# Startup of the first batch: decay table loaded in two column halves with separate semaphores, the ScalarE deviation moved ahead of the weight folding, and the Exp table warm-up moved into the gap between the two fold steps

A Trainium2 kernel in raw Bass, reviewed for correctness before it was run.

## The reference

~~~python
import numpy as np
import jax
import jax.numpy as jnp
def _softmax(x, axis=-1):
    return jax.nn.softmax(x, axis=axis)
def _gelu(x):
    return jax.nn.gelu(x, approximate=True)
def _silu(x):
    return jax.nn.silu(x)
def _sigmoid(x):
    return jax.nn.sigmoid(x)
def _layernorm(x, axis=-1, eps=1e-05):
    m = jnp.mean(x, axis=axis, keepdims=True)
    v = jnp.var(x, axis=axis, keepdims=True)
    return (x - m) / jnp.sqrt(v + eps)
def _scatter_add(tgt, idx, src, axis=0):
    return tgt.at[idx].add(src)
def _segment_sum(src, seg, n):
    return jax.ops.segment_sum(src, seg, n)
kernel_name = 'mk_seq_preln_d1_jaxref_r8_ab4b14'
def setup_inputs(seed: int=0):
    np.random.seed(seed)
    _w = jnp.asarray
    def _L0_attn_setup():
        import jax, jax.numpy as jnp
        import numpy as np
        D_MODEL = 128
        N_HEADS = 16
        HEAD_DIM = D_MODEL // N_HEADS
        D_LATENT = 32
        LAMBDA_DECAY = 0.01
        TIME_STEP = 0.01
        CLAMP = 10000.0
        def _reference_tuple_inner(x, Wq, Wk, Wv, Wo, W_down_kv, W_up_k, W_up_v):
            B, S, _ = x.shape
            q = x @ Wq
            k = x @ Wk
            v = x @ Wv
            latent_kv = (k + v) @ W_down_kv
            k_rec = latent_kv @ W_up_k
            v_rec = latent_kv @ W_up_v
            def heads(t):
                return t.reshape(B, S, N_HEADS, HEAD_DIM).transpose(0, 2, 1, 3)
            qh, kh, vh = (heads(q), heads(k_rec), heads(v_rec))
            scale = 1.0 / (jnp.sqrt(jnp.float32(D_MODEL)) + 1e-08)
            scores = jnp.einsum('bhqd,bhkd->bhqk', qh, kh) * scale
            scores = jnp.clip(jnp.nan_to_num(scores, nan=-1000000000.0), -CLAMP, CLAMP)
            idx = jnp.arange(S, dtype=jnp.float32)
            decay = jnp.exp(-LAMBDA_DECAY * TIME_STEP * jnp.abs(idx[:, None] - idx[None, :]))
            scores = scores * decay[None, None, :, :]
            scores = jnp.clip(jnp.nan_to_num(scores, nan=-1000000000.0), -CLAMP, CLAMP)
            attn = jax.nn.softmax(scores, axis=-1)
            out = jnp.einsum('bhqk,bhkd->bhqd', attn, vh)
            out = out.transpose(0, 2, 1, 3).reshape(B, S, D_MODEL)
            return (out @ Wo, latent_kv)
        key = jax.random.key(seed)
        ks = jax.random.split(key, 8)
        B, S = (2, 256)
        def w(k, i, o):
            return jax.random.normal(k, (i, o), dtype=jnp.float32) * 0.02
        return {'x': jax.random.normal(ks[0], (B, S, D_MODEL), dtype=jnp.float32), 'Wq': w(ks[1], D_MODEL, D_MODEL), 'Wk': w(ks[2], D_MODEL, D_MODEL), 'Wv': w(ks[3], D_MODEL, D_MODEL), 'Wo': w(ks[4], D_MODEL, D_MODEL), 'W_down_kv': w(ks[5], D_MODEL, D_LATENT), 'W_up_k': w(ks[6], D_LATENT, D_MODEL), 'W_up_v': w(ks[7], D_LATENT, D_MODEL)}
    _L0_attn_in = _L0_attn_setup()
    def _L0_ffn_setup():
        import jax, jax.numpy as jnp
        import numpy as np
        FEATURES = 128
        D_IN = 128
        def fp8_gemm_optimized(x, input_scale, kernel, kernel_scale):
            s_in = input_scale[0]
            s_k = kernel_scale[0]
            x_q = (x.astype(jnp.float32) / s_in).astype(jnp.float8_e4m3fn)
            k_q = (kernel.astype(jnp.float32) / s_k).astype(jnp.float8_e4m3fn)
            y = jnp.dot(x_q.astype(jnp.float32), k_q.astype(jnp.float32), preferred_element_type=jnp.float32)
            return y * (s_in * s_k)
        key = jax.random.key(seed)
        kx, kk, kb = jax.random.split(key, 3)
        x = jax.random.normal(kx, (4, 1024, D_IN), dtype=jnp.float32)
        limit = np.sqrt(6.0 / (D_IN + FEATURES)).astype(np.float32)
        kernel = jax.random.uniform(kk, (D_IN, FEATURES), dtype=jnp.float32, minval=-limit, maxval=limit).astype(jnp.bfloat16)
        input_scale = jnp.ones((1,), dtype=jnp.float32)
        kernel_scale = jnp.ones((1,), dtype=jnp.float32)
        bias = jnp.zeros((FEATURES,), dtype=jnp.bfloat16)
        return {'x': x, 'kernel': kernel, 'input_scale': input_scale, 'kernel_scale': kernel_scale, 'bias': bias}
    _L0_ffn_in = _L0_ffn_setup()
    _d = {'L0_attn_x': _L0_attn_in['x'], 'L0_attn_Wq': _L0_attn_in['Wq'], 'L0_attn_Wk': _L0_attn_in['Wk'], 'L0_attn_Wv': _L0_attn_in['Wv'], 'L0_attn_Wo': _L0_attn_in['Wo'], 'L0_attn_W_down_kv': _L0_attn_in['W_down_kv'], 'L0_attn_W_up_k': _L0_attn_in['W_up_k'], 'L0_attn_W_up_v': _L0_attn_in['W_up_v'], 'L0_ffn_kernel': _L0_ffn_in['kernel'], 'L0_ffn_input_scale': _L0_ffn_in['input_scale'], 'L0_ffn_kernel_scale': _L0_ffn_in['kernel_scale'], 'L0_ffn_bias': _L0_ffn_in['bias']}
    _x0 = _d['L0_attn_x']
    _d['L0_attn_x'] = jax.random.normal(jax.random.fold_in(jax.random.key(seed), 1), (4, 1024, 128), dtype=_x0.dtype)
    del _x0
    return _d
def reference(L0_attn_x, L0_attn_Wq, L0_attn_Wk, L0_attn_Wv, L0_attn_Wo, L0_attn_W_down_kv, L0_attn_W_up_k, L0_attn_W_up_v, L0_ffn_kernel, L0_ffn_input_scale, L0_ffn_kernel_scale, L0_ffn_bias):
    def _L0_attn_ref(x, Wq, Wk, Wv, Wo, W_down_kv, W_up_k, W_up_v):
        import jax, jax.numpy as jnp
        import numpy as np
        D_MODEL = 128
        N_HEADS = 16
        HEAD_DIM = D_MODEL // N_HEADS
        D_LATENT = 32
        LAMBDA_DECAY = 0.01
        TIME_STEP = 0.01
        CLAMP = 10000.0
        def _reference_tuple_inner(x, Wq, Wk, Wv, Wo, W_down_kv, W_up_k, W_up_v):
            B, S, _ = x.shape
            q = x @ Wq
            k = x @ Wk
            v = x @ Wv
            latent_kv = (k + v) @ W_down_kv
            k_rec = latent_kv @ W_up_k
            v_rec = latent_kv @ W_up_v
            def heads(t):
                return t.reshape(B, S, N_HEADS, HEAD_DIM).transpose(0, 2, 1, 3)
            qh, kh, vh = (heads(q), heads(k_rec), heads(v_rec))
            scale = 1.0 / (jnp.sqrt(jnp.float32(D_MODEL)) + 1e-08)
            scores = jnp.einsum('bhqd,bhkd->bhqk', qh, kh) * scale
            scores = jnp.clip(jnp.nan_to_num(scores, nan=-1000000000.0), -CLAMP, CLAMP)
            idx = jnp.arange(S, dtype=jnp.float32)
            decay = jnp.exp(-LAMBDA_DECAY * TIME_STEP * jnp.abs(idx[:, None] - idx[None, :]))
            scores = scores * decay[None, None, :, :]
            scores = jnp.clip(jnp.nan_to_num(scores, nan=-1000000000.0), -CLAMP, CLAMP)
            attn = jax.nn.softmax(scores, axis=-1)
            out = jnp.einsum('bhqk,bhkd->bhqd', attn, vh)
            out = out.transpose(0, 2, 1, 3).reshape(B, S, D_MODEL)
            return (out @ Wo, latent_kv)
        return _reference_tuple_inner(x, Wq, Wk, Wv, Wo, W_down_kv, W_up_k, W_up_v)[0]
    def _L0_ffn_ref(x, kernel, input_scale, kernel_scale, bias):
        import jax, jax.numpy as jnp
        import numpy as np
        FEATURES = 128
        D_IN = 128
        def fp8_gemm_optimized(x, input_scale, kernel, kernel_scale):
            s_in = input_scale[0]
            s_k = kernel_scale[0]
            x_q = (x.astype(jnp.float32) / s_in).astype(jnp.float8_e4m3fn)
            k_q = (kernel.astype(jnp.float32) / s_k).astype(jnp.float8_e4m3fn)
            y = jnp.dot(x_q.astype(jnp.float32), k_q.astype(jnp.float32), preferred_element_type=jnp.float32)
            return y * (s_in * s_k)
        dtype = jnp.bfloat16
        x = x.astype(dtype)
        orig_shape = x.shape
        x2 = x.reshape(-1, x.shape[-1])
        y = fp8_gemm_optimized(x2, input_scale, kernel, kernel_scale)
        y = y.astype(dtype) + bias
        return y.reshape(orig_shape[:-1] + (FEATURES,))
    x = L0_attn_x
    x = x + _L0_attn_ref(_layernorm(x, axis=-1), L0_attn_Wq, L0_attn_Wk, L0_attn_Wv, L0_attn_Wo, L0_attn_W_down_kv, L0_attn_W_up_k, L0_attn_W_up_v)
    x = x + _L0_ffn_ref(_layernorm(x, axis=-1), L0_ffn_kernel, L0_ffn_input_scale, L0_ffn_kernel_scale, L0_ffn_bias)
    return x
_drawn_inputs = setup_inputs
def setup_inputs(seed=0):
    import zlib
    import numpy as np
    out = dict(_drawn_inputs(seed))
    spreads = {'L0_ffn_bias': (0.0, 0.268)}
    factors = {'L0_attn_Wq': 8.0,
     'L0_attn_Wk': 8.0,
     'L0_attn_Wv': 8.0,
     'L0_attn_Wo': 8.0,
     'L0_attn_W_down_kv': 8.0,
     'L0_attn_W_up_k': 8.0,
     'L0_attn_W_up_v': 8.0}
    for name, (base, spread) in spreads.items():
        noise = np.random.default_rng([zlib.crc32(name.encode()), seed]).standard_normal(out[name].shape)
        drawn = base * np.exp(spread * noise) if base else spread * noise
        out[name] = jnp.asarray(drawn.astype(out[name].dtype))
    for name, factor in factors.items():
        out[name] = (out[name] * factor).astype(out[name].dtype)
    return out
~~~

## The kernel before

This version passed the check below.

Parts that the change does not touch are left out, as marked.

~~~python
import concourse.bass as bass
from concourse import mybir
from contextlib import ExitStack
F32 = mybir.dt.float32
BF16 = mybir.dt.bfloat16
I32 = mybir.dt.int32
ALU = mybir.AluOpType
ACT = mybir.ActivationFunctionType
AX = mybir.AxisListType
B, S, D = 4, 1024, 128
H, HD = 16, 8
DL = 32
P = 128
NT = B * S // P
NB = S // P
HG = 4
G = H // HG
CH = 512
VW = HD + 1
SCALE = 1.0 / (float(D) ** 0.5 + 1e-8)
CLAMP = 10000.0
EPS = 1e-5
SCORE_BOUND = 40.0
VALUE_BOUND = 1e16
NORM_LIMIT = (SCORE_BOUND / SCALE) ** 2 / 1.02
PLUS, MINUS = range(2)
NEG, POS = range(2)
NAN_SCALE = 3.0e38 / (464.0 * 464.0)
TABLE = 2 * S - P
PARTS = 3
PRODUCTS = 8
STAGED = 4
STORED = 3
KL = S // 2
KP = S - 2 * P
KN = 2 * KP
# ... lines 37 to 39 left out
PIECES = ("early keys", "early queries", "late keys", "late queries")
FIRST_PIECES = ("early keys 0", "early queries", "early keys 1", "late keys", "late queries")
# ... lines 42 to 47 left out
RSQRT_MAGIC = float(0x5F3759DF)
UNITS = 2 * B
QUADS = UNITS * G * NB
SLOTS = 2 * QUADS
UNIT_QUADS = G * NB
STREAM = 2 * UNIT_QUADS
RING = 4
F32_GROUPS = 1
FIRST_ORDER = (0, 1, 2, 3, 4, 5, 6, 7)
ORDERS = [tuple(4 * ((_qh + _i) % 2) + _i // 2 for _i in range(NB)) for _qh in range(2)]
WORK, PV = 7, 6
# ... lines 59 to 70 left out
FIXED = [0]
for _s in range(SLOTS):
    FIXED.append(FIXED[-1] + (variant(_s // 2)[1] is not None))
FIRST_VALUES = 1
JOBS = [(FIRST_VALUES, "v", 0), (3, "v", 1), (5, "q", 1), (22, "n", 0)]
def is_shared(unit):
    return unit // 2 < B - 1
TAIL_ROWS = [28 if not is_shared(_u) else 34 if _u % 2 else 30 for _u in range(UNITS)]
TAIL_PRODUCTS = [30 if not is_shared(_u) else 36 if _u % 2 else 34 for _u in range(UNITS)]
# ... lines 80 to 91 left out
LOOPED_UNITS = 2 * B
JOB_ORDER = [(_k, _i) for _, _k, _i in JOBS] + [(_k, UNITS + _n) for _n in range(LOOPED_UNITS) for _k in ("proj", "xqT", "y")]
PE_SIDE = {_q: (_k, _i) for _q, _k, _i in JOBS}
DVE_SIDE = {_q + (_q > FIRST_VALUES): (_k, _i) for _q, _k, _i in JOBS}
def build(nc, x, wq, wkT, wvT, wo, wd, wuk, wuv, w8, s_in, s_k, bias, decay_rows, decay_table,
          const_cols, out, qt_dram, kt_dram, qp_dram, kp_dram):
    with ExitStack() as ctx:
        def sb(name, shape, dt=F32):
            return ctx.enter_context(nc.sbuf_tensor(name, shape, dt))
        def sem(name):
            return ctx.enter_context(nc.semaphore(name))
        X = sb("X", [P, 2, NB, D])
# ... lines 104 to 114 left out
        V = sb("V", [P, NT, H, VW])
        probs = sb("probs", [P, RING, HG, CH])
        decay = sb("decay", [P, 2, S])
        pv_out = sb("pv_out", [P, 2, CH])
        o_raw = sb("o_raw", [P, 2, CH])
# ... lines 120 to 122 left out
        OT = sb("OT", [P, 2, CH])
# ... lines 124 to 153 left out
        stats = sb("stats", [P, NB, 6])
        mv = sb("mv", [P, NB, 2])
        rs = sb("rs", [P, 3, NB])
        stats2 = sb("stats2", [P, 4, 6])
        mv2 = sb("mv2", [P, 4, 2])
        rs2 = sb("rs2", [P, 3, 4])
        tops = sb("tops", [P, 2, B])
        tops_T = sb("tops_T", [B, 2 * P])
        oks = sb("oks", [P, 8])
        ones = sb("ones", [P, 1])
        eps = sb("eps", [P, 1])
        flag = sb("flag", [1, 1], I32)
        gen = probs[:, :, :, :].rearrange("p r j n -> p (r j n)")
        g_clip, g_dec_s, g_p, g_pT_s = [gen[:, i * S:(i + 1) * S] for i in range(4)]
        g_otok = gen[:, 4 * S:5 * S]
        gen_k = Qs[:, :, :, :, :, :].rearrange("p g t h v n -> p (g t h v n)").bitcast(F32)
        g_table_s = gen_k[:, 0:TABLE]
        g_q, g_k = gen_k[0:HD, 2 * S:3 * S], gen_k[0:HD, 3 * S:4 * S]
        ps = ctx.enter_context(nc.psum_tensor("ps", [P, 8, CH], F32))
        ps_all = ps[:, :, :].rearrange("p b n -> p (b n)")
        work, pv = ps[:, WORK, :], ps[:, PV, :]
        work16 = work.bitcast(BF16)[:, 0:CH]
        x_in = [sem(f"x_in{b}") for b in range(B)]
        x_half = sem("x_half")
        w_in = sem("w_in")
        eye_in = sem("eye_in")
        fold_in = sem("fold_in")
        wq_in = sem("wq_in")
        decay_in = sem("decay_in")
        const_in = sem("const_in")
        late_in = sem("late_in")
        dve_step = sem("dve_step")
        pool_step = sem("pool_step")
        tiles_clear = sem("tiles_clear")
        fold_pe = sem("fold_pe")
        fold_act = sem("fold_act")
        v_ones = sem("v_ones")
        stats_ready = sem("stats_ready")
        var_ready = sem("var_ready")
        std_ready = sem("std_ready")
        xn_ready = [sem(f"xn_ready{h}") for h in range(2)]
        tr_ps = sem("tr_ps")
        xnT_ready = sem("xnT_ready")
        q_ps = sem("q_ps")
        k_ps = sem("k_ps")
        v_ps = sem("v_ps")
        q_sb = sem("q_sb")
        k_sb = sem("k_sb")
        v_sb = sem("v_sb")
        km0_ready = sem("km0_ready")
        q0_ready = sem("q0_ready")
        parts_ready = sem("parts_ready")
        parts_out = [sem(f"parts_out{v}") for v in range(2)]
        stage_in = [sem(f"stage_in{g}") for g in range(G)]
        stage_more = sem("stage_more")
# ... lines 209 to 258 left out
        LAST = UNITS - 1
        HALF = CH // 2
# ... lines 261 to 270 left out
        g_exp = sem("g_exp")
        g_tr = sem("g_tr")
        g_pT = sem("g_pT")
        g_o = sem("g_o")
        g_norm = sem("g_norm")
        g_otr = sem("g_otr")
        def emptied(kind, i):
            if kind in ("T", "q", "k", "v"):
                return {"T": xnT_ready, "q": q_sb, "k": k_sb, "v": v_sb}[kind], i + 1
            if kind in ("sp", "proj", "xqT", "y"):
                return {"sp": ot_ready, "proj": x1_ready, "xqT": xqT_ready, "y": y_ready}[kind], i + 1
            return {"turn": turned, "n": tops_ready, "flags": oks_ready, "flag": flag_ready}[kind], i + 1
        block = ctx.enter_context(nc.Block())
        def rows(unit):
            return slice(unit * CH, (unit + 1) * CH)
        @block.sync
        def _(sp):
            x_t = x.rearrange("(t p) d -> p t d", p=P)
            def load_x(b):
                sp.dma_start(X[:, b % 2, :, :], x_t[:, b * NB:(b + 1) * NB, :]).then_inc(x_in[b], 16)
            sp.dma_start(X[:, 0, 0:4, :], x_t[:, 0:4, :]).then_inc(x_half, 16)
            sp.dma_start(X[:, 0, 4:NB, :], x_t[:, 4:NB, :]).then_inc(x_in[0], 16)
            sp.dma_start(eye[:, :], const_cols[:, 0:P]).then_inc(eye_in, 16)
            sp.dma_start(wq_s[:, :], wq[:, :]).then_inc(wq_in, 16)
            sp.wait_ge(fold_in, 48)
            sp.dma_start(consts[:, :], const_cols[:, P:6 * P + 32 + HD + G]).then_inc(const_in, 16)
            sp.dma_start(decay[:, :, :].rearrange("p a n -> p (a n)"),
                         decay_rows.broadcast_to([P, 2 * S])).then_inc(decay_in, 16)
            sp.wait_ge(decay_in, 16)
            load_x(1)
            sp.dma_start(bias_s[:, :], bias.broadcast_to([P, D])).then_inc(late_in, 16)
            sp.dma_start(scales[:, 0:1], s_in.broadcast_to([P, 1])).then_inc(late_in, 16)
            sp.dma_start(scales[:, 1:2], s_k.broadcast_to([P, 1])).then_inc(late_in, 16)
            def store_keys(b, piece, to, at):
                n = to.stop - to.start
                sp.wait_ge(parts_ready, pieces_made(b, piece))
                for j in range(STORED):
                    rows = slice(PARTS * j, min(PARTS * j + PARTS, PRODUCTS))
                    sp.dma_start(kp_dram[b, :, rows, to], parts[:, 0, j:j + 1, at:at + n]
                                 .broadcast_to([P, rows.stop - rows.start, n])).then_inc(parts_out[0], 16)
            def store_queries(b, piece, qh):
                sp.wait_ge(parts_ready, pieces_made(b, piece))
                for j in range(STORED):
                    rows = slice(PARTS * j, min(PARTS * j + PARTS, PRODUCTS))
                    sp.dma_start(qp_dram[b, :, rows, qh * S:(qh + 1) * S],
                                 parts[:, 1, 0:rows.stop - rows.start, :]).then_inc(parts_out[1], 16)
            def load_keys(b, g, cols, count):
                for i in range(2):
                    heads = slice(32 * i + HD * g, 32 * i + HD * g + HD)
                    k_rows = kp_dram[b].rearrange("(t p) r n -> p r t n", t=2)[heads, :, :, :]
                    sp.dma_start(Ks[64 * i:64 * i + 64, g, :, cols],
                                 k_rows.rearrange("d r t n -> (d r) t n")[:, :, cols]).then_inc(count, 16)
            def load_queries(b, g, halves, count):
                cols = slice(halves.start * S, halves.stop * S)
                for i in range(2):
                    heads = slice(32 * i + HD * g, 32 * i + HD * g + HD)
                    q_rows = qp_dram[b].rearrange("(t p) r n -> p r t n", t=2)[heads, :, :, :]
                    sp.dma_start(Qs[64 * i:64 * i + 64, g, :, halves, :, :].rearrange("p t h v n -> p t (h v n)"),
                                 q_rows.rearrange("d r t n -> (d r) t n")[:, :, cols]).then_inc(count, 16)
            def stage(b, g):
                for which in range(2):
# ... lines 332 to 334 left out
            def store_qk(b):
                cols = slice(b * S, (b + 1) * S)
                sp.wait_ge(k_sb, 2 * b + 2)
                sp.dma_start(kt_dram[:, cols], kT[:, :]).then_inc(kt_out, 16)
                sp.wait_ge(q_sb, 2 * b + 2)
                sp.dma_start(qt_dram[:, cols], qT[:, :]).then_inc(qt_out, 16)
            def load_x1(unit):
                if unit >= 2:
# ... lines 343 to 442 left out
        def _(pool):
            steps = [0]
            def chain(ins):
                steps[0] += 1
                ins.then_inc(pool_step, 1)
                pool.wait_ge(pool_step, steps[0])
            nc.gpsimd.memset(V[:, :, :, HD:VW], 1.0).then_inc(v_ones, 1)
            def inverse_std(moments, r):
# ... lines 451 to 458 left out
            def normalise(b):
                pool.wait_ge(stats_ready, b + 1)
                inverse_std(mv, rs)
                for half in range(2):
                    tiles = slice(4 * half, 4 * half + 4)
                    x4 = X[:, b % 2, tiles, :]
                    mean = mv[:, tiles, 0:1].broadcast_to([P, 4, D])
                    istd = rs[:, 1, tiles].rearrange("p (t o) -> p t o", o=1).broadcast_to([P, 4, D])
                    chain(nc.gpsimd.tensor_tensor(x4, x4, mean, ALU.subtract))
                    nc.gpsimd.tensor_tensor(x4, x4, istd, ALU.mult).then_inc(xn_ready[half], 1)
            def decayed_keys(v, cols, at):
                n = cols.stop - cols.start
                chain(nc.gpsimd.tensor_tensor(rest[:, at:at + n], kT[:, cols], decay[:, 1 - v, cols], ALU.mult))
            def decayed_queries(qh):
                cols = slice(qh * CH, (qh + 1) * CH)
                q2 = qT[:, cols].rearrange("p (o n) -> p o n", o=1).broadcast_to([P, 2, CH])
                chain(nc.gpsimd.tensor_tensor(rest.rearrange("p (v n) -> p v n", v=2), q2, decay[:, :, cols], ALU.mult))
            def split(which, n, at):
                r = rest[:, 0:n]
# ... lines 478 to 481 left out
                chain(nc.gpsimd.tensor_tensor(to[2], r, to[1], ALU.subtract))
                pool.sem_inc(parts_ready, 1)
            def split_queries_of_first_group():
                r, q = rest, Q0.rearrange("p v n -> p (v n)")
# ... lines 486 to 489 left out
                chain(nc.gpsimd.tensor_tensor(to[2], r, to[1], ALU.subtract))
                pool.sem_inc(parts_ready, 1)
            def stored_before(b, which, more):
                pool.wait_ge(parts_out[which], 16 * STORED * (pieces_out(b, which) + more))
            def early_parts(b):
                pool.wait_ge(k_sb, 2 * b + 2)
                pool.wait_ge(n_ps, b)
                stored_before(b, 0, 0)
                decayed_keys(PLUS, slice(0, 2 * P), 0)
                decayed_keys(MINUS, slice(2 * P, S), 2 * P)
                split(0, S, 0)
                pool.wait_ge(q_sb, 2 * b + 1)
                stored_before(b, 1, 0)
                decayed_queries(0)
                split(1, S, 0)
            def late_keys(b):
                stored_before(b, 0, 1)
                decayed_keys(PLUS, slice(2 * P, KP), 0)
                split(0, KL, 0)
            def late_queries(b):
                pool.wait_ge(q_sb, 2 * b + 2)
                stored_before(b, 1, 1)
                decayed_queries(1)
                split(1, S, 0)
            def squares(b):
                nc.gpsimd.tensor_tensor(sq[:, 0, :], qT[:, :], qT[:, :], ALU.mult)
                nc.gpsimd.tensor_tensor(sq[:, 1, :], kT[:, :], kT[:, :], ALU.mult).then_inc(sq_ready, 1)
            def to_grid(unit):
                pool.wait_ge(magic_ready, unit + 1)
                chain(nc.gpsimd.tensor_tensor(xs[:, :], xs[:, :], magic[:, :], ALU.add))
                nc.gpsimd.tensor_tensor(xs[:, :], xs[:, :], magic[:, :], ALU.subtract).then_inc(rounded, 1)
            def rows_istd(unit):
                pool.wait_ge(moments_ready, unit + 1)
                inverse_std(mv2, rs2)
                pool.sem_inc(istd_ready, 1)
            def result(unit):
                own = X1[:, unit % 2, :]
                y3 = yb[:, :].rearrange("p (t d) -> p t d", d=D)
                pool.wait_ge(y_ready, unit + 1)
                chain(nc.gpsimd.tensor_tensor(y3, y3, bias_s[:, :].rearrange("p (o d) -> p o d", o=1)
                                              .broadcast_to([P, 4, D]), ALU.add))
                nc.gpsimd.tensor_tensor(own, own, yb[:, :], ALU.add).then_inc(res_ready, 1)
            pool.wait_ge(decay_in, 16)
            pool.wait_ge(k_sb, 1)
            decayed_keys(PLUS, slice(0, 2 * P), 0)
            decayed_keys(MINUS, slice(2 * P, CH), 2 * P)
            split(0, CH, 0)
            pool.wait_ge(q0_ready, 2)
            split_queries_of_first_group()
            pool.wait_ge(k_sb, 2)
            decayed_keys(MINUS, slice(CH, S), 0)
            split(0, CH, CH)
            late_keys(0)
            normalise(1)
            late_queries(0)
            squares(0)
            for b in range(B):
                if 0 < b < B - 1:
                    normalise(b + 1)
                if b > 0:
                    result(2 * b - 2)
                    rows_istd(2 * b - 1)
                    to_grid(2 * b - 1)
                if b < B - 1:
                    early_parts(b + 1)
                    if b > 0:
                        result(2 * b - 1)
                    late_keys(b + 1)
                    late_queries(b + 1)
                    squares(b + 1)
                else:
                    result(2 * b - 1)
                rows_istd(2 * b)
                to_grid(2 * b)
            result(UNITS - 2)
            pool.wait_ge(flag_ready, 1)
            general = pool.value_load(flag[0:1, 0:1], min_val=0, max_val=1)
            with pool.If(general > 0):
                for unit in range(UNITS, 2 * UNITS):
                    rows_istd(unit)
                    to_grid(unit)
                    result(unit)
            with pool.Else():
                pool.nop()
        @block.scalar
        def _(act):
            act.dma_start(wkT_s[:, :], wkT[:, :]).then_inc(w_in, 16)
            act.dma_start(wvT_s[:, :], wvT[:, :]).then_inc(w_in, 16)
            for dst, src in ((wd_s, wd), (wuk_s, wuk), (wuv_s, wuv)):
                act.dma_start(dst[:, :], src[:, :]).then_inc(fold_in, 16)
            def deviation(n, moments, r):
                act.wait_ge(var_ready, n + 1)
                nc.scalar.activation(r[:, 0, :], moments[:, :, 1], ACT.Sqrt, bias=eps[:, :]).then_inc(std_ready, 1)
            act.wait_ge(tiles_clear, 1)
            nc.scalar.activation(oks[:, 4:5], ones[:, :], ACT.Sqrt)
            act.wait_ge(fold_pe, 1)
            nc.scalar.copy(wdown_T[:, :], ps[0:DL, 7, 0:D]).then_inc(fold_act, 1)
            act.wait_ge(fold_pe, 2)
            nc.scalar.copy(wk_eff[:, :], ps[:, 6, 0:D]).then_inc(fold_act, 1)
            nc.scalar.copy(wv_eff[:, :], ps[:, 6, D:2 * D]).then_inc(fold_act, 1)
            deviation(0, mv, rs)
            nc.scalar.activation(oks[:, 4:5], ones[:, :], ACT.Exp, scale=SCALE)
            act.dma_start(wo_s[:, :], wo[:, :]).then_inc(late_in, 16)
            act.dma_start(w8_s[:, :], w8[:, :]).then_inc(late_in, 16)
            act.wait_ge(tr_ps, 1)
            nc.scalar.copy(xnT[:, 0:CH], ps[:, 4, :]).then_inc(xnT_ready, 1)
            act.wait_ge(km0_ready, 2)
            nc.scalar.copy(kT[:, 0:CH], ps[:, 5, :]).then_inc(k_sb, 1)
            act.wait_ge(tr_ps, 2)
            nc.scalar.copy(xnT[:, CH:S], ps[:, 7, :]).then_inc(xnT_ready, 1)
            act.wait_ge(q0_ready, 2)
            nc.scalar.copy(qT[:, 0:CH], ps[:, 6, :]).then_inc(q_sb, 1)
            def second_keys():
                act.wait_ge(km0_ready, 3)
                nc.scalar.copy(kT[:, CH:S], ps[:, 6, :]).then_inc(k_sb, 1)
            for s in range(SLOTS):
                quad, jp = divmod(s, 2)
                if jp == 0 and quad >= RING:
                    act.wait_ge(pv_done, quad - RING + 1)
                if variant(quad)[1] is None:
                    act.wait_ge(qk_done, s + 1)
                else:
                    act.wait_ge(fixed, FIXED[s + 1])
                bank = 2 * (s % 3)
                nc.scalar.activation(probs[:, quad % RING, 2 * jp:2 * jp + 2, :].rearrange("p j n -> p (j n)"),
                                     ps_all[:, bank * CH:(bank + 2) * CH], ACT.Exp, scale=SCALE).then_inc(exp_done, 1)
                if s == 1:
                    second_keys()
            nc.scalar.activation(oks[:, 4:5], ones[:, :], ACT.Sqrt)
            for half in range(2):
                act.wait_ge(back_ps, half + 1)
                nc.scalar.copy(OT[:, LAST % 2, half_cols[half]], ps[:, 2 + half, 0:HALF]).then_inc(ot_halves[half][0], 1)
            deviation(1, mv2, rs2)
            for half in range(2):
                act.wait_ge(xn2_ready, half + 1)
                nc.scalar.activation(xs[:, half_cols[half]], xn2[:, half_cols[half]], ACT.Copy,
                                     scale=rscales[:, 0:1]).then_inc(xs_ready, 1)
            for half in range(2):
                act.wait_ge(*xqT_ps_halves[half])
# ... lines 629 to 632 left out
            with act.If(general > 0):
                for b in range(B):
                    with act.Fori(0, H) as h:
                        for t in range(NB):
                            act.wait_ge(g_max, (b * H + h) * NB + t + 1)
                            nc.scalar.activation(g_p, g_dec_s, ACT.Exp, bias=oks[:, 7:8]).then_inc(g_exp, 1)
                    for half in range(2):
                        act.wait_ge(g_otr, 2 * b + half + 1)
# ... lines 641 to 644 left out
        def _(pe):
# ... lines 646 to 665 left out
            def project_k(n, bank):
                cols = slice(n % 2 * CH, n % 2 * CH + CH)
                pe.wait_ge(xnT_ready, n + 1)
                nc.tensor.matmul(bank, wk_eff[:, :], xnT[:, cols], start=True, stop=True).then_inc(k_ps, 1)
            def project_q(n, bank):
                cols = slice(n % 2 * CH, n % 2 * CH + CH)
                nc.tensor.matmul(bank, wq_s[:, :], xnT[:, cols], start=True, stop=True).then_inc(q_ps, 1)
            def project_v(n, bank):
                for t in range(4):
# ... lines 675 to 690 left out
            def sum_oks(bank):
                nc.tensor.matmul(bank[0:1, 0:1], oks[:, 0:1], ones[:, :], start=True, stop=True).then_inc(flag_ps, 1)
            def spread_sums(unit, bank):
                pe.wait_ge(spread, unit + 1)
# ... lines 695 to 887 left out
        def _(dve):
# ... lines 889 to 909 left out
            def tile_moments(tiles):
                settle()
                for t in tiles:
                    step(nc.vector.bn_aggr(mv[:, t, :], stats[:, t, :]))
            nc.vector.memset(xn2[:, :], 0.0)
            nc.vector.memset(oks[:, :], 0.0)
            nc.vector.memset(eps[:, :], EPS)
            nc.vector.memset(ones[:, :], 1.0).then_inc(tiles_clear, 1)
            dve.wait_ge(x_half, 16)
            tile_stats(0, range(4))
            dve.wait_ge(x_in[0], 16)
            tile_stats(0, range(4, NB))
            tile_moments(range(NB))
            settle()
            dve.sem_inc(var_ready, 1)
            invert_deviation(0, mv, rs)
            dve.sem_inc(stats_ready, 1)
            for half in range(2):
                for t in range(4 * half, 4 * half + 4):
                    last = nc.vector.tensor_scalar(X[:, 0, t, :], X[:, 0, t, :], mv[:, t, 0:1], rs[:, 1, t:t + 1],
                                                   ALU.subtract, ALU.mult)
                last.then_inc(xn_ready[half], 1)
            def first_keys(g, v, cols, src):
                return nc.vector.scalar_tensor_tensor(out=K0[:, g, cols], in0=src, scalar=rows_of[g],
                                                      in1=decay[:, 1 - v, cols], op0=ALU.mult, op1=ALU.mult)
            def first_queries(v, src):
                nc.vector.tensor_tensor(Q0[:, v, :], src, decay[:, v, 0:CH], ALU.mult).then_inc(q0_ready, 1)
            dve.wait_ge(decay_in, 16)
            dve.wait_ge(const_in, 16)
            dve.wait_ge(q_ps, 1)
            first_queries(PLUS, ps[:, 6, :])
            dve.wait_ge(k_ps, 1)
            first_keys(0, PLUS, slice(0, 2 * P), ps[:, 5, 0:2 * P]).then_inc(km0_ready, 1)
            first_keys(0, MINUS, slice(2 * P, CH), ps[:, 5, 2 * P:CH]).then_inc(km0_ready, 1)
            first_queries(MINUS, ps[:, 6, :])
            def prepare_weights(i):
                w8f, w8m = xs[:, 0:D], magic[:, 0:D]
                if i == 0:
                    dve.wait_ge(late_in, 16 * 5)
                    step(nc.vector.reciprocal(rscales[:, :], scales[:, :]))
                    nc.vector.tensor_copy(eye16[:, :], eye[:, :])
                elif i == 1:
                    settle()
                    step(nc.vector.tensor_scalar(w8f, w8_s[:, :], rscales[:, 1:2], None, ALU.mult))
                    step(nc.vector.tensor_tensor(oscale[:, :], scales[:, 0:1], scales[:, 1:2], ALU.mult))
                elif i == 2:
                    settle()
                    step(nc.vector.tensor_scalar(w8m.bitcast(I32), w8f.bitcast(I32), 0x7F800000, None, ALU.bitwise_and))
                elif i == 3:
                    settle()
                    step(nc.vector.tensor_scalar(w8m, w8m, 2.0 ** -6, 1.5 * 2.0 ** 20, ALU.max, ALU.mult))
                elif i == 4:
                    settle()
                    step(nc.vector.tensor_tensor(w8f, w8f, w8m, ALU.add))
# ... lines 964 to 973 left out
            def fix(s):
# ... lines 975 to 980 left out
                own = ps[:, bank:bank + 2, lo:hi]
                factors = consts[:, at:at + hi - lo].rearrange("p (o n) -> p o n", o=1).broadcast_to([P, 2, hi - lo])
                dve.wait_ge(qk_done, s + 1)
                nc.vector.tensor_tensor(own, own, factors, ALU.mult).then_inc(fixed, 1)
# ... lines 985 to 995 left out
            def widen_sums(unit):
# ... lines 997 to 999 left out
                nc.vector.tensor_tensor(wide[:, :].rearrange("p (c t) -> p c t", c=HD),
                                        rec[:, :].rearrange("p (o t) -> p o t", o=1).broadcast_to([P, HD, CH // HD]),
                                        place.rearrange("p (c o) -> p c o", o=1).broadcast_to([P, HD, CH // HD]),
                                        ALU.mult).then_inc(spread, 1)
            def divide_by_sums(unit):
# ... lines 1005 to 1045 left out
            def divide_rows_by_sums(g, bank, tiles, count):
# ... lines 1047 to 1052 left out
                nc.vector.tensor_tensor(heads, rows[:, :, :, 0:HD],
                                        rec_tok[:, tiles, :].rearrange("p t (j o) -> p t j o", o=1)
                                        .broadcast_to([P, n, HG, HD]), ALU.mult).then_inc(turned, 1)
            def empty_work(kind, i):
                half = i % 2
                cols = slice(half * CH, (half + 1) * CH)
                if kind == "T":
                    dve.wait_ge(tr_ps, i + 1)
                    if half == 0:
                        dve.wait_ge(v_ps, i)
                    nc.vector.tensor_copy(xnT[:, cols], work).then_inc(xnT_ready, 1)
                elif kind == "k":
                    dve.wait_ge(k_ps, i + 1)
                    if half == 0:
                        dve.wait_ge(kt_out, 8 * i)
                        dve.wait_ge(sq_ready, i // 2)
                    nc.vector.tensor_copy(kT[:, cols], work).then_inc(k_sb, 1)
                elif kind == "q":
                    dve.wait_ge(q_ps, i + 1)
                    if half == 0:
                        dve.wait_ge(qt_out, 8 * i)
                        dve.wait_ge(parts_ready, pieces_made(i // 2 - 1, "late queries"))
                    nc.vector.tensor_copy(qT[:, cols], work).then_inc(q_sb, 1)
                elif kind == "v":
                    dve.wait_ge(v_ps, i + 1)
# ... lines 1078 to 1102 left out
            def judge():
                dve.wait_ge(flags_ps, 1)
                step(nc.vector.tensor_copy(tops_T[:, :], ps[0:B, WORK, 0:2 * P]))
                step(nc.vector.tensor_reduce(oks[:, 1:2], wv_eff[:, :], AX.X, ALU.max, apply_absolute_value=True))
                settle()
                step(nc.vector.tensor_tensor(tops_T[:, 0:32], tops_T[:, 0:32], tops_T[:, 32:64], ALU.max))
                step(nc.vector.tensor_tensor(tops_T[:, 64:96], tops_T[:, 64:96], tops_T[:, 96:128], ALU.max))
                step(nc.vector.tensor_reduce(oks[0:B, 2:3], tops_T[:, P:2 * P], AX.X, ALU.add))
                settle()
                step(nc.vector.tensor_tensor(tops_T[:, 0:32], tops_T[:, 0:32], tops_T[:, 64:96], ALU.mult))
                step(nc.vector.tensor_scalar(oks[:, 0:1], oks[:, 1:2], VALUE_BOUND / (D * 12.0), None, ALU.is_le))
                step(nc.vector.tensor_scalar(oks[0:B, 2:3], oks[0:B, 2:3], 3.0e38, None, ALU.is_le))
                settle()
                step(nc.vector.tensor_reduce(oks[0:B, 3:4], tops_T[:, 0:32], AX.X, ALU.max))
                settle()
                step(nc.vector.tensor_scalar(oks[0:B, 3:4], oks[0:B, 3:4], NORM_LIMIT, None, ALU.is_le))
                settle()
                step(nc.vector.tensor_tensor(oks[0:B, 3:4], oks[0:B, 3:4], oks[0:B, 2:3], ALU.mult))
                settle()
                nc.vector.tensor_tensor(oks[0:B, 0:1], oks[0:B, 0:1], oks[0:B, 3:4], ALU.add).then_inc(oks_ready, 1)
            def prepare_rows(b, at):
                if b == 1:
# ... lines 1125 to 1138 left out
                    widen_sums(unit)
                elif at == 13:
                    row_stats(unit)
                elif at == 15:
                    row_moments()
                    dve.sem_inc(moments_ready, 1)
                wait = 2 if late == 2 else 0
                if at == 21 + wait:
                    normalise_rows(unit, range(4))
                elif at == 22 + wait:
                    divide_rows()
                elif at == (26 if late == 2 else 23):
                    grid_of_rows(0)
                    grid_of_rows(1)
                elif at == 27 + wait:
                    quantise(unit, 0)
                if at == 27 + wait + (late > 0):
                    quantise(unit, 1)
            def lateness(unit):
                return 0 if not is_shared(unit) else 1 + unit % 2
            for quad in range(QUADS):
                unit, at = divmod(quad, UNIT_QUADS)
                b = unit // 2
                fix(2 * quad)
                fix(2 * quad + 1)
                if quad == 0:
                    dve.wait_ge(k_ps, 2)
                    first_keys(0, MINUS, slice(CH, S), ps[:, 6, :]).then_inc(km0_ready, 1)
                if quad % NB == 1 and quad > NB:
                    copy_pv(quad // NB - 1)
                if quad in DVE_SIDE:
                    empty_work(*DVE_SIDE[quad])
                if b < B - 1:
                    prepare_rows(b + 1, quad % STREAM)
                if b < B - 2:
                    prepare_rows(b + 2, quad % STREAM - STREAM)
                if 16 <= quad < 24:
                    prepare_weights(quad - 16)
                if unit > 0:
                    tail(unit - 1, at, lateness(unit))
            def finish(unit):
                residual(unit)
                for at in range(13, 28):
                    tail(unit, at, 0)
                empty_work("xqT", unit)
                empty_work("y", unit)
            own = X1[:, LAST % 2, :]
            for half in range(2):
                dve.wait_ge(pv_done, QUADS)
                if half == 0:
                    dve.wait_ge(turn_ps, G - 2)
                nc.vector.tensor_copy(pv_out[0:96 + VW, (QUADS // NB - 1) % 2, half_cols[half]],
                                      pv[0:96 + VW, half_cols[half]]).then_inc(pv_half, 1)
# ... lines 1192 to 1224 left out
            for half in range(2):
# ... lines 1226 to 1231 left out
                step(nc.vector.tensor_tensor(y3, y3, bias_s[:, :].rearrange("p (o d) -> p o d", o=1)
                                             .broadcast_to([P, 2, D]), ALU.add))
                settle()
                nc.vector.tensor_tensor(own[:, half_cols[half]], own[:, half_cols[half]], yh,
# ... lines 1236 to 1240 left out
            with dve.If(general > 0):
# ... lines 1242 to 1244 left out
                for b in range(B):
                    with dve.Fori(0, H) as h:
                        for t in range(NB):
                            n = (b * H + h) * NB + t
                            done = 4 * n
                            dve.wait_ge(g_scores, n + 1)
                            nc.vector.tensor_scalar(g_clip, ps_all[:, 0:S], SCALE, -CLAMP, ALU.mult, ALU.max).then_inc(g_step, 1)
                            dve.wait_ge(g_step, done + 1)
                            dve.sem_inc(g_scores_free, 1)
# ... lines 1254 to 1257 left out
                            dve.wait_ge(g_step, done + 2)
                            nc.vector.tensor_reduce(oks[:, 6:7], g_dec_s, AX.X, ALU.max).then_inc(g_step, 1)
                            dve.wait_ge(g_step, done + 3)
                            nc.vector.tensor_scalar(oks[:, 7:8], oks[:, 6:7], -1.0, None, ALU.mult).then_inc(g_max, 1)
                            dve.wait_ge(g_tr, n + 1)
                            nc.vector.tensor_copy(g_pT_s, ps_all[:, 2 * CH:2 * CH + S]).then_inc(g_pT, 1)
                            dve.wait_ge(g_o, n + 1)
                            nc.vector.reciprocal(oks[:, 5:6], ps[:, 4, HD:VW]).then_inc(g_step, 1)
                            dve.wait_ge(g_step, done + 4)
                            nc.vector.tensor_scalar(g_otok[:, bass.ds(t * D + h * HD, HD)], ps[:, 4, 0:HD],
                                                    oks[:, 5:6], None, ALU.mult).then_inc(g_norm, 1)
                    for half in range(2):
                        finish(UNITS + 2 * b + half)
            with dve.Else():
                dve.nop()
_INS = ['L0_attn_x', 'L0_attn_Wq', 'L0_attn_Wk', 'L0_attn_Wv', 'L0_attn_Wo', 'L0_attn_W_down_kv', 'L0_attn_W_up_k',
        'L0_attn_W_up_v', 'L0_ffn_kernel', 'L0_ffn_input_scale', 'L0_ffn_kernel_scale', 'L0_ffn_bias']
_TURNED = ('L0_attn_Wk', 'L0_attn_Wv')
def constants():
# ... lines 1277 to 1288 left out
    rows_of = (p % 32 // HD == np.arange(G)[None, :]).astype(np.float64)
    return {"decay_rows": rows, "decay_table": table,
            "const_cols": np.concatenate([np.eye(P), fix_plus, fix_minus, head_sum, same_head, place, rows_of], 1)}
def kernel(**inputs):
# ... lines 1293 to 1306 left out
    args = [nc.dram_tensor(n, a.shape, mybir.dt.from_np(a.dtype), kind="ExternalInput").ap() for n, a in arrays.items()]
    out = nc.dram_tensor("out", (B * S, D), F32, kind="ExternalOutput").ap()
    qt_dram = nc.dram_tensor("qt_dram", (P, B * S), F32, kind="Internal").ap()
    kt_dram = nc.dram_tensor("kt_dram", (P, B * S), F32, kind="Internal").ap()
    qp_dram = nc.dram_tensor("qp_dram", (B, P, PRODUCTS, 2 * S), BF16, kind="Internal").ap()
    kp_dram = nc.dram_tensor("kp_dram", (B, P, PRODUCTS, KN), BF16, kind="Internal").ap()
# ... lines 1313 to 1316 left out
~~~

## The change

The change shortens the path to the first attention scores. The broadcast decay table arrives as two DMAs, one per half of the columns, so VectorE and GpSimd can build the first keys and queries from columns 0 to 511 while the second half is still loading. ScalarE computes the first batch's standard deviation before it waits for the weight folding, so normalisation overlaps the fold. It loads the Exp table in the gap between the two fold steps.

~~~diff
--- before.py
+++ after.py
@@ -178,8 +178,9 @@
         w_in = sem("w_in")
         eye_in = sem("eye_in")
         fold_in = sem("fold_in")
         wq_in = sem("wq_in")
+        decay_half = sem("decay_half")
         decay_in = sem("decay_in")
         const_in = sem("const_in")
         late_in = sem("late_in")
         dve_step = sem("dve_step")
@@ -293,10 +294,13 @@
             sp.dma_start(eye[:, :], const_cols[:, 0:P]).then_inc(eye_in, 16)
             sp.dma_start(wq_s[:, :], wq[:, :]).then_inc(wq_in, 16)
             sp.wait_ge(fold_in, 48)
             sp.dma_start(consts[:, :], const_cols[:, P:6 * P + 32 + HD + G]).then_inc(const_in, 16)
-            sp.dma_start(decay[:, :, :].rearrange("p a n -> p (a n)"),
-                         decay_rows.broadcast_to([P, 2 * S])).then_inc(decay_in, 16)
+            for half in range(2):
+                cols = slice(half * CH, (half + 1) * CH)
+                sp.dma_start(decay[:, :, cols], decay_rows.rearrange("o (a n) -> o a n", a=2)[:, :, cols]
+                             .broadcast_to([P, 2, CH])).then_inc((decay_half, decay_in)[half], 16)
+            sp.wait_ge(decay_half, 16)
             sp.wait_ge(decay_in, 16)
             load_x(1)
             sp.dma_start(bias_s[:, :], bias.broadcast_to([P, D])).then_inc(late_in, 16)
             sp.dma_start(scales[:, 0:1], s_in.broadcast_to([P, 1])).then_inc(late_in, 16)
@@ -528,15 +532,16 @@
                 pool.wait_ge(y_ready, unit + 1)
                 chain(nc.gpsimd.tensor_tensor(y3, y3, bias_s[:, :].rearrange("p (o d) -> p o d", o=1)
                                               .broadcast_to([P, 4, D]), ALU.add))
                 nc.gpsimd.tensor_tensor(own, own, yb[:, :], ALU.add).then_inc(res_ready, 1)
-            pool.wait_ge(decay_in, 16)
+            pool.wait_ge(decay_half, 16)
             pool.wait_ge(k_sb, 1)
             decayed_keys(PLUS, slice(0, 2 * P), 0)
             decayed_keys(MINUS, slice(2 * P, CH), 2 * P)
             split(0, CH, 0)
             pool.wait_ge(q0_ready, 2)
             split_queries_of_first_group()
+            pool.wait_ge(decay_in, 16)
             pool.wait_ge(k_sb, 2)
             decayed_keys(MINUS, slice(CH, S), 0)
             split(0, CH, CH)
             late_keys(0)
@@ -581,15 +586,15 @@
                 act.wait_ge(var_ready, n + 1)
                 nc.scalar.activation(r[:, 0, :], moments[:, :, 1], ACT.Sqrt, bias=eps[:, :]).then_inc(std_ready, 1)
             act.wait_ge(tiles_clear, 1)
             nc.scalar.activation(oks[:, 4:5], ones[:, :], ACT.Sqrt)
+            deviation(0, mv, rs)
             act.wait_ge(fold_pe, 1)
             nc.scalar.copy(wdown_T[:, :], ps[0:DL, 7, 0:D]).then_inc(fold_act, 1)
+            nc.scalar.activation(oks[:, 4:5], ones[:, :], ACT.Exp, scale=SCALE)
             act.wait_ge(fold_pe, 2)
             nc.scalar.copy(wk_eff[:, :], ps[:, 6, 0:D]).then_inc(fold_act, 1)
             nc.scalar.copy(wv_eff[:, :], ps[:, 6, D:2 * D]).then_inc(fold_act, 1)
-            deviation(0, mv, rs)
-            nc.scalar.activation(oks[:, 4:5], ones[:, :], ACT.Exp, scale=SCALE)
             act.dma_start(wo_s[:, :], wo[:, :]).then_inc(late_in, 16)
             act.dma_start(w8_s[:, :], w8[:, :]).then_inc(late_in, 16)
             act.wait_ge(tr_ps, 1)
             nc.scalar.copy(xnT[:, 0:CH], ps[:, 4, :]).then_inc(xnT_ready, 1)
@@ -933,9 +938,9 @@
                 return nc.vector.scalar_tensor_tensor(out=K0[:, g, cols], in0=src, scalar=rows_of[g],
                                                       in1=decay[:, 1 - v, cols], op0=ALU.mult, op1=ALU.mult)
             def first_queries(v, src):
                 nc.vector.tensor_tensor(Q0[:, v, :], src, decay[:, v, 0:CH], ALU.mult).then_inc(q0_ready, 1)
-            dve.wait_ge(decay_in, 16)
+            dve.wait_ge(decay_half, 16)
             dve.wait_ge(const_in, 16)
             dve.wait_ge(q_ps, 1)
             first_queries(PLUS, ps[:, 6, :])
             dve.wait_ge(k_ps, 1)
@@ -1161,8 +1166,9 @@
                 b = unit // 2
                 fix(2 * quad)
                 fix(2 * quad + 1)
                 if quad == 0:
+                    dve.wait_ge(decay_in, 16)
                     dve.wait_ge(k_ps, 2)
                     first_keys(0, MINUS, slice(CH, S), ps[:, 6, :]).then_inc(km0_ready, 1)
                 if quad % NB == 1 and quad > NB:
                     copy_pv(quad // NB - 1)
~~~

## The check

The check is the build for the chip, then a run in the instruction-level simulator with its race detector on. The run must end, and the outputs must be finite and agree with the reference within bounds. The ways it can end:

A. it passes
B. a data race: two accesses to the same memory (SBUF, PSUM or DRAM) that nothing orders, a PSUM bank conflict among them
C. a semaphore race: a wait that different increments can meet, or an increment or clear that is not ordered with a wait and can change what the wait sees
D. deadlock or hang: instructions wait on each other for ever, whether the build finds the cycle, the simulator stops, or the run times out
E. NaN or inf turns up in an output or on the way
F. wrong values: finite, but they differ from the reference by more than the check allows
G. a read of memory that was never written or still holds another tile's data, or an access out of bounds
H. the build refuses the kernel: no space, an operand or instruction that the hardware rules do not allow, or a check of the builder such as low-precision accumulation
I. the chip stops the program with an error

## The review, before the run

**Decay halves: who reads what.** `decay` is [P, 2, 1024]. The first DMA fills columns 0:512 of both rows and signals `decay_half`. The second fills 512:1024 and signals `decay_in`. Each has its own semaphore, reaches 16 once, and is waited at 16, so no wait can be met by the other DMA.

- VectorE before the slot loop: `first_queries` reads `decay[:, v, 0:CH]`. `first_keys` PLUS reads row 1, columns 0:256. `first_keys` MINUS reads row 0, columns 256:512. All lie in the first half, behind `dve.wait_ge(decay_half, 16)`.
- VectorE at quad 0: `first_keys(0, MINUS, slice(CH, S), ...)` reads 512:1024 and now follows `dve.wait_ge(decay_in, 16)`. The two `fix` calls before it read `consts`, covered by `const_in`.
- GpSimd: the first two `decayed_keys` read 0:256 and 256:512. `split_queries_of_first_group` works from Q0. The next read, 512:1024, follows the new `pool.wait_ge(decay_in, 16)`. `late_keys(0)` reads 256:768, by which time both waits have passed. Later batches follow in program order.

The second DMA may be in flight while the first half is read. Per partition it writes bytes 2048:4096 and 6144:8192; the early reads stay in 0:2048 and 4096:6144. These are disjoint, though interleaved. The passing kernel already has interleaved DMA stores in flight together on `kp_dram`, so an exact overlap test is likely.

**DMA shape.** [1, 2S] becomes [1, 2, S], is sliced to [1, 2, 512] and broadcast to [P, 2, 512], matching the destination. This needs `decay_rows` to be two-dimensional; its definition is left out, but the old broadcast to [P, 2S] fits. One more semaphore should not approach the 256 on the core, of which some are reserved.

**Deadlock on ScalarE.** `deviation(0, mv, rs)` now precedes `act.wait_ge(fold_pe, 1)`. It waits for `var_ready`, which VectorE raises after the x loads and statistics; the visible part of that path needs nothing from ScalarE beyond the earlier code. TensorE must fold before it waits for `xn_ready`; in the old order anything else would have hung. The fold's weight DMAs are issued before all of this. There is no cycle.

**PSUM banks with the new overlap.** Normalisation no longer waits for the fold copies, so the transposes may run while ScalarE reads `ps[:, 6, ...]`.
- The first transpose goes to bank 4 and the second to bank 7.
- The bank 7 fold result was read into `wdown_T` with `fold_act`, which the second fold step needs first.
- Bank 6 is next written by `project_q`, which needs `xnT`. The copy into `xnT` still follows both fold copies on ScalarE, so it cannot overtake them.

**Counts.** `fold_act` still gets 3, `std_ready` 1 and `var_ready` 1 on this path. The Sqrt and Exp warm-ups use inputs already covered by `tiles_clear`. Values are unchanged.

**Least trusted place.** The Sqrt and Exp warm-ups both write `oks[:, 4:5]`. Before, a path led from the first through `fold_act`, TensorE and `act.wait_ge(fold_pe, 2)` to the second. Now the Exp warm-up stands before that wait. The `var_ready` wait and the `fold_pe >= 1` wait do not depend on ScalarE having finished anything, so only program order separates the two writes.

Two other ScalarE instructions stand between them, the engine's queue is strict FIFO, and no visible code reads that column. The Trainium skill's VectorE page reports a same-engine read after write as unsafe without a semaphore; this is a write after write, which in-order execution should keep in order. A detector that demands a semaphore here too would report a race. Nothing shown settles that rule, but the hazard is benign on an in-order engine.

Chances: A 0.66, B 0.23, C 0.01, D 0.03, E 0.01, F 0.02, G 0.01, H 0.03, I 0.00.

Forecast: A

## The result

The version failed with a data race.

~~~text
RaceCondition: Single-core race (core 0)
WRITE(oks) without proper synchronization with prior op WRITE(oks) which is Activation instruction #6, but this WRITE is only synchronized with Activation instructions through #0.
Prior Instruction I-1636 : ACT Activation wait:S[tiles_clear]>=1 out=[dt.float32@oks_set+4:[[8, 128], [1, 1]]] in=[dt.float32@ones_set:[[1, 128], [1, 1]], 0, 1, 0] func=ActivationFunctionType.Sqrt 
Current Instruction I-1641 : ACT Activation out=[dt.float32@oks_set+4:[[8, 128], [1, 1]]] in=[dt.float32@ones_set:[[1, 128], [1, 1]], 0, 0.08838834757019343, 0] func=ActivationFunctionType.Exp 
~~~

## The repair

A later version passed the same check. Against the failing version:

~~~diff
--- before.py
+++ after.py
@@ -156,18 +156,19 @@
         rs = sb("rs", [P, 3, NB])
         stats2 = sb("stats2", [P, 4, 6])
         mv2 = sb("mv2", [P, 4, 2])
         rs2 = sb("rs2", [P, 3, 4])
         tops = sb("tops", [P, 2, B])
         tops_T = sb("tops_T", [B, 2 * P])
         oks = sb("oks", [P, 8])
         ones = sb("ones", [P, 1])
         eps = sb("eps", [P, 1])
+        unread = sb("unread", [P, 3])
         flag = sb("flag", [1, 1], I32)
         gen = probs[:, :, :, :].rearrange("p r j n -> p (r j n)")
         g_clip, g_dec_s, g_p, g_pT_s = [gen[:, i * S:(i + 1) * S] for i in range(4)]
         g_otok = gen[:, 4 * S:5 * S]
         gen_k = Qs[:, :, :, :, :, :].rearrange("p g t h v n -> p (g t h v n)").bitcast(F32)
         g_table_s = gen_k[:, 0:TABLE]
         g_q, g_k = gen_k[0:HD, 2 * S:3 * S], gen_k[0:HD, 3 * S:4 * S]
         ps = ctx.enter_context(nc.psum_tensor("ps", [P, 8, CH], F32))
         ps_all = ps[:, :, :].rearrange("p b n -> p (b n)")
@@ -580,23 +581,23 @@
         def _(act):
             act.dma_start(wkT_s[:, :], wkT[:, :]).then_inc(w_in, 16)
             act.dma_start(wvT_s[:, :], wvT[:, :]).then_inc(w_in, 16)
             for dst, src in ((wd_s, wd), (wuk_s, wuk), (wuv_s, wuv)):
                 act.dma_start(dst[:, :], src[:, :]).then_inc(fold_in, 16)
             def deviation(n, moments, r):
                 act.wait_ge(var_ready, n + 1)
                 nc.scalar.activation(r[:, 0, :], moments[:, :, 1], ACT.Sqrt, bias=eps[:, :]).then_inc(std_ready, 1)
             act.wait_ge(tiles_clear, 1)
-            nc.scalar.activation(oks[:, 4:5], ones[:, :], ACT.Sqrt)
+            nc.scalar.activation(unread[:, 0:1], ones[:, :], ACT.Sqrt)
             deviation(0, mv, rs)
             act.wait_ge(fold_pe, 1)
             nc.scalar.copy(wdown_T[:, :], ps[0:DL, 7, 0:D]).then_inc(fold_act, 1)
-            nc.scalar.activation(oks[:, 4:5], ones[:, :], ACT.Exp, scale=SCALE)
+            nc.scalar.activation(unread[:, 1:2], ones[:, :], ACT.Exp, scale=SCALE)
             act.wait_ge(fold_pe, 2)
             nc.scalar.copy(wk_eff[:, :], ps[:, 6, 0:D]).then_inc(fold_act, 1)
             nc.scalar.copy(wv_eff[:, :], ps[:, 6, D:2 * D]).then_inc(fold_act, 1)
             act.dma_start(wo_s[:, :], wo[:, :]).then_inc(late_in, 16)
             act.dma_start(w8_s[:, :], w8[:, :]).then_inc(late_in, 16)
             act.wait_ge(tr_ps, 1)
             nc.scalar.copy(xnT[:, 0:CH], ps[:, 4, :]).then_inc(xnT_ready, 1)
             act.wait_ge(km0_ready, 2)
             nc.scalar.copy(kT[:, 0:CH], ps[:, 5, :]).then_inc(k_sb, 1)
@@ -614,19 +615,19 @@
                 if variant(quad)[1] is None:
                     act.wait_ge(qk_done, s + 1)
                 else:
                     act.wait_ge(fixed, FIXED[s + 1])
                 bank = 2 * (s % 3)
                 nc.scalar.activation(probs[:, quad % RING, 2 * jp:2 * jp + 2, :].rearrange("p j n -> p (j n)"),
                                      ps_all[:, bank * CH:(bank + 2) * CH], ACT.Exp, scale=SCALE).then_inc(exp_done, 1)
                 if s == 1:
                     second_keys()
-            nc.scalar.activation(oks[:, 4:5], ones[:, :], ACT.Sqrt)
+            nc.scalar.activation(unread[:, 2:3], ones[:, :], ACT.Sqrt)
             for half in range(2):
                 act.wait_ge(back_ps, half + 1)
                 nc.scalar.copy(OT[:, LAST % 2, half_cols[half]], ps[:, 2 + half, 0:HALF]).then_inc(ot_halves[half][0], 1)
             deviation(1, mv2, rs2)
             for half in range(2):
                 act.wait_ge(xn2_ready, half + 1)
                 nc.scalar.activation(xs[:, half_cols[half]], xn2[:, half_cols[half]], ACT.Copy,
                                      scale=rscales[:, 0:1]).then_inc(xs_ready, 1)
             for half in range(2):
~~~

## Which parts matter

Each of these was run through the same check:

- only the part of the repair at lines 165 to 165 (from `flag = sb("flag", [1, 1], I32)`) of the failing version: failed with a data race, as before
- the repair without its part at lines 589 to 589 (from `nc.scalar.activation(oks[:, 4:5], ones[:, :], ACT.Sqrt)`) of the failing version: passed the check
- the repair without its part at lines 593 to 593 (from `nc.scalar.activation(oks[:, 4:5], ones[:, :], ACT.Exp, scale=SCALE)`) of the failing version: passed the check
- the repair without its part at lines 623 to 623 (from `nc.scalar.activation(oks[:, 4:5], ones[:, :], ACT.Sqrt)`) of the failing version: passed the check

## Why

**The fault.** Two throwaway ScalarE activations write the same column. `nc.scalar.activation(oks[:, 4:5], ones[:, :], ACT.Sqrt)` and `nc.scalar.activation(oks[:, 4:5], ones[:, :], ACT.Exp, scale=SCALE)` both target column 4 of `oks`. The change moved the second one to a place where no semaphore shows that the first has finished.

**Order in the version that passed:**
1. Sqrt warm-up into column 4.
2. `wdown_T` copy, which increments `fold_act`.
3. `act.wait_ge(fold_pe, 2)`.
4. The two `ps[:, 6, ...]` copies and `deviation(0, mv, rs)`.
5. Exp warm-up into column 4.

TensorE's second fold step uses `wdown_T`, so `fold_pe` should reach 2 only after `fold_act` has been raised. That wait therefore told ScalarE that its own `wdown_T` copy had completed, and with it the earlier Sqrt. The TensorE lines are left out, so this path is inferred from the pass and from the names.

**Order in the failing version.** The Exp stands after `act.wait_ge(fold_pe, 1)` and the copy, but before `act.wait_ge(fold_pe, 2)`. From the first Sqrt to the Exp, ScalarE performs two further waits.
- `var_ready` is raised by VectorE before it uses any ScalarE result.
- `fold_pe >= 1` is raised before the `wdown_T` copy exists.

Neither carries back the completion of the first Sqrt. The tool says the same: the Exp is "only synchronized with Activation instructions through #0", while the prior write is "Activation instruction #6". The detector does not take program order on ScalarE as ordering for two writes to the same bytes.

**What the repair does.** It allocates `unread` with three columns and sends the three warm-ups to columns 0, 1 and 2. The first Sqrt and the Exp then no longer overlap, so no ordering is needed. This removes the conflict itself; it does not hide it from the detector.

**What the part runs decide.**
- Allocating `unread` alone failed as before, so the allocation only provides space.
- The repair passed without its change at line 589, with the Exp in `unread` and the first Sqrt still in `oks`.
- It also passed without its change at line 593, with the first Sqrt in `unread` and the Exp still in `oks`.

Each of those two redirections can therefore stand in for the other: with line 623 redirected, it was enough that the first Sqrt and the Exp write different bytes. The redirection of the late Sqrt at line 623 is not needed when both of the others are made, because the repair passed without it.

Redirecting only one of the first two, with line 623 also left alone, was not run. Moving the Exp back below `act.wait_ge(fold_pe, 2)` should restore the old ordering path; that was not run either.

The decay halves, their semaphores and the moved `deviation` call are kept in the version that passed, so none of them is enough to cause this failure.

## On a chip

Harm on a chip is unlikely: the Trainium skill's PSUM page calls ScalarE's queue strict FIFO, and no printed line reads `oks[:, 4:5]`, so the order of two dead writes would not reach the output. The skill's VectorE page measures a stale same-engine read after a write without a semaphore, but nothing shown measures two unordered ScalarE writes. No chip run is shown.

## The review in hindsight

The review found the exact pair of writes, explained that the old path ran through `fold_act`, TensorE and `act.wait_ge(fold_pe, 2)`, and called this the least trusted place. It then forecast A with B at 0.23.

The step that went wrong is "this is a write after write, which in-order execution should keep in order". That answers what the engine would do, while the check asks whether a semaphore orders the two accesses. The remark that two other ScalarE instructions stand between them has no weight either, since neither wait there reports the completion of the first Sqrt.

For this pair, the passing version was no evidence that the detector accepts unordered same-engine writes, because the review's own trace showed that pair ordered through semaphores. The kernel also pays for same-engine ordering elsewhere: `chain` increments `pool_step` and makes the same engine wait for it. With the ordering path shown to be gone and the race detector known to be on, the suspicion was not closed by any line of code and B was the better forecast.

The checks of the decay halves, PSUM banks and deadlock agree with the repaired version, which keeps those changes and passes.

## What to carry to other kernels

When an instruction off TensorE is moved earlier past a wait, list every earlier write by the same engine to its output and check that a wait or an explicit drain still in front of it proves that write complete. A dummy output counts: two warm-up activations into one scratch column with no semaphore path between them were a race to this detector, although no printed line reads the column. Program order on one engine did not satisfy the detector here, and giving dummy results separate columns removed the conflict without any wait.
